# Start-up of the first image pair: group statistics handed to GpSimd, and the pair's own-half stationary weights copied on VectorE

A Trainium2 kernel in raw Bass, reviewed for correctness before it was run.

## The reference

~~~python
import numpy as np
import jax
import jax.numpy as jnp
def _softmax(x, axis=-1):
    return jax.nn.softmax(x, axis=axis)
def _gelu(x):
    return jax.nn.gelu(x, approximate=True)
def _silu(x):
    return jax.nn.silu(x)
def _sigmoid(x):
    return jax.nn.sigmoid(x)
def _layernorm(x, axis=-1, eps=1e-05):
    m = jnp.mean(x, axis=axis, keepdims=True)
    v = jnp.var(x, axis=axis, keepdims=True)
    return (x - m) / jnp.sqrt(v + eps)
def _scatter_add(tgt, idx, src, axis=0):
    return tgt.at[idx].add(src)
def _segment_sum(src, seg, n):
    return jax.ops.segment_sum(src, seg, n)
kernel_name = 'mk_conv_preact_d1_conv_nchw256_r4_735293'
def setup_inputs(seed: int=0):
    np.random.seed(seed)
    _w = jnp.asarray
    def _rec_inputs():
        import jax
        import jax.numpy as jnp
        _gk = jax.random.key(seed)
        x = -0.0002091 + 1 * jax.random.normal(jax.random.fold_in(_gk, 1), (32, 64, 56, 56), jnp.float32)
        return x
    x = _rec_inputs()
    def _L0_conv_setup():
        import jax, jax.numpy as jnp
        import numpy as np
        B, CIN, COUT, H, W, K, KH, KW = (32, 64, 64, 56, 56, 4, 3, 3)
        STRIDE, PAD = ((1, 1), [(1, 1), (1, 1)])
        key = jax.random.key(seed)
        ks = jax.random.split(key, 8)
        s_w = 1.0 / np.sqrt(CIN * KH * KW)
        return {'x': jax.random.normal(ks[0], (B, CIN, H, W), jnp.float32), 'weight': jax.random.normal(ks[1], (K, COUT, CIN, KH, KW), jnp.float32) * s_w, 'bias': jax.random.normal(ks[2], (K, COUT), jnp.float32) * s_w, 'fc1_w': jax.random.normal(ks[3], (K, CIN), jnp.float32) / np.sqrt(CIN), 'fc1_b': jax.random.normal(ks[4], (K,), jnp.float32) * 0.01, 'fc2_w': jax.random.normal(ks[5], (K, K), jnp.float32) / np.sqrt(K), 'fc2_b': jax.random.normal(ks[6], (K,), jnp.float32) * 0.01}
    _L0_conv_all = _L0_conv_setup()
    _L0_conv_in = {k: v for k, v in _L0_conv_all.items() if k in ('weight', 'bias', 'fc1_w', 'fc1_b', 'fc2_w', 'fc2_b')}
    del _L0_conv_all
    return {'x': x, 'L0_conv_weight': _L0_conv_in['weight'], 'L0_conv_bias': _L0_conv_in['bias'], 'L0_conv_fc1_w': _L0_conv_in['fc1_w'], 'L0_conv_fc1_b': _L0_conv_in['fc1_b'], 'L0_conv_fc2_w': _L0_conv_in['fc2_w'], 'L0_conv_fc2_b': _L0_conv_in['fc2_b']}
def reference(x, L0_conv_weight, L0_conv_bias, L0_conv_fc1_w, L0_conv_fc1_b, L0_conv_fc2_w, L0_conv_fc2_b):
    import jax
    import jax.numpy as jnp
    def _L0_conv_ref(x, weight, bias, fc1_w, fc1_b, fc2_w, fc2_b):
        import jax, jax.numpy as jnp
        import numpy as np
        B, CIN, COUT, H, W, K, KH, KW = (32, 64, 64, 56, 56, 4, 3, 3)
        STRIDE, PAD = ((1, 1), [(1, 1), (1, 1)])
        pooled = x.mean(axis=(2, 3))
        a = jax.nn.relu(jnp.einsum('bc,kc->bk', pooled, fc1_w) + fc1_b)
        att = jax.nn.softmax(jnp.einsum('bk,jk->bj', a, fc2_w) + fc2_b, axis=1)
        agg_w = jnp.einsum('bk,koihw->boihw', att, weight)
        agg_b = att @ bias
        def conv_one(xi, wi):
            return jax.lax.conv_general_dilated(xi[None], wi, window_strides=STRIDE, padding=PAD, dimension_numbers=('NCHW', 'OIHW', 'NCHW'))[0]
        out = jax.vmap(conv_one)(x, agg_w)
        return out + agg_b[:, :, None, None]
    def _gn(v, G=32, eps=1e-05):
        B_, C_, H_, W_ = v.shape
        g = v.reshape(B_, G, C_ // G, H_, W_)
        m = jnp.mean(g, axis=(2, 3, 4), keepdims=True)
        s = jnp.var(g, axis=(2, 3, 4), keepdims=True)
        return ((g - m) / jnp.sqrt(s + eps)).reshape(v.shape)
    def _ln_c(v, eps=1e-06):
        m = jnp.mean(v, axis=1, keepdims=True)
        s = jnp.var(v, axis=1, keepdims=True)
        return (v - m) / jnp.sqrt(s + eps)
    def _ln_t(v, eps=1e-05):
        m = jnp.mean(v, axis=-1, keepdims=True)
        s = jnp.var(v, axis=-1, keepdims=True)
        return (v - m) / jnp.sqrt(s + eps)
    def _to_tokens(v):
        B_, C_, H_, W_ = v.shape
        return v.reshape(B_, C_, H_ * W_).transpose(0, 2, 1)
    def _from_tokens(t, like):
        B_, C_, H_, W_ = like.shape
        return t.transpose(0, 2, 1).reshape(B_, C_, H_, W_)
    x = x + _L0_conv_ref(_gn(x), L0_conv_weight, L0_conv_bias, L0_conv_fc1_w, L0_conv_fc1_b, L0_conv_fc2_w, L0_conv_fc2_b)
    return x
_drawn_inputs = setup_inputs
def setup_inputs(seed=0):
    import zlib
    import numpy as np
    out = dict(_drawn_inputs(seed))
    spreads = {}
    factors = {'L0_conv_bias': 3.014,
     'L0_conv_fc1_w': 8.0,
     'L0_conv_fc1_b': 8.0,
     'L0_conv_fc2_w': 8.0,
     'L0_conv_fc2_b': 8.0}
    for name, (base, spread) in spreads.items():
        noise = np.random.default_rng([zlib.crc32(name.encode()), seed]).standard_normal(out[name].shape)
        drawn = base * np.exp(spread * noise) if base else spread * noise
        out[name] = jnp.asarray(drawn.astype(out[name].dtype))
    for name, factor in factors.items():
        out[name] = (out[name] * factor).astype(out[name].dtype)
    return out
~~~

## The kernel before

This version passed the check below.

~~~python
import concourse.bass as bass
from concourse import mybir
from concourse.alu_op_type import AluOpType as ALU
from contextlib import ExitStack
B, C, H, W, K, TAPS = 32, 64, 56, 56, 4, 9
PAIRS = B // 2
P = 2 * C
PIX = H * W
PW = W + 2
PAD = (H + 2) * PW
ROWS = 8
GROUPS = H // ROWS
GN = ROWS * W
SPLIT = PAD // 2
TOP = 4 * GN
TAP_ORDER = (0, 1, 2, 6, 8, 3, 4, 5, 7)
CENTRE = TAP_ORDER.index(4)
LO_TAPS = 5
XSCALE = 512.0
WLIMIT = 32000.0
EPS = 1e-5
FC1, BIAS, B1, FC2, B2 = 0, K, 2 * K, 3 * K, 3 * K + K * K
SMALL = B2 + K
TOP_BANKS = 3
EARLY_BANKS, LATE_BANKS = range(2), range(2, GROUPS)
W_SEM = 16 * 8
H_SEM = 16 * 4
L_SEM = 16 * 2
O_SEM = 16 * 2
def dynamic_conv(nc, x, w_t, small, out):
    fp32, fp16 = mybir.dt.float32, mybir.dt.float16
    ACT, AX = mybir.ActivationFunctionType, mybir.AxisListType
    x_d = x.rearrange("(p i) c h w -> p (i c) (h w)", i=2)
    out_d = out.rearrange("(p i) c h w -> p (i c) (h w)", i=2)
    ctx = ExitStack()
    with ctx:
        def sb(name, shape, dt=fp32):
            return ctx.enter_context(nc.sbuf_tensor(name, shape, dt))
        def sem(name):
            return ctx.enter_context(nc.semaphore(name))
        x_sb = [sb(f"x{i}", [P, PIX]) for i in range(2)]
        o_sb = [sb(f"o{i}", [P, PIX]) for i in range(2)]
        xh = sb("xh", [P, PAD], fp16)
        xl = sb("xl", [P, PAD], fp16)
        LOW, BELOW, RIGHT = range(3)
        mov = [[sb(f"mov{i}{m}", [P, 3, PAD], fp16) for m in range(2)] for i in range(2)]
        w_sb = sb("w_sb", [P, K, TAPS * C])
        mix = sb("mix", [P, TAPS * C])
        wh = sb("wh", [P, TAPS * C], fp16)
        wl = sb("wl", [P, TAPS * C], fp16)
        st_hi = [[sb(f"st_hi{i}{m}", [P, TAPS * C], fp16) for m in range(2)] for i in range(2)]
        st_lo = [[sb(f"st_lo{i}{m}", [P, LO_TAPS * C], fp16) for m in range(2)] for i in range(2)]
        small_sb = sb("small_sb", [P, SMALL])
        group = sb("group", [P, P])
        image = sb("image", [P, P])
        ones = sb("ones", [P, P])
        eye = sb("eye", [P, C])
        CONSTS = (EPS, -0.5, 1.5, XSCALE, -XSCALE)
        consts = sb("consts", [P, len(CONSTS)])
        warm = sb("warm", [P, 1])
        spare = sb("spare", [P, 1])
        wpart = sb("wpart", [P, 1])
        wmax = sb("wmax", [P, 1])
        stats = sb("stats", [P, GROUPS, 6])
        mv = sb("mv", [P, 2])
        dev = sb("dev", [P, 1])
        dev2 = sb("dev2", [P, 1])
        gvar = sb("gvar", [P, 1])
        pooled = sb("pooled", [P, 1])
        noff = sb("noff", [P, 1])
        var = sb("var", [P, 1])
        root = sb("root", [P, 1])
        newton = sb("newton", [P, 4])
        rstd = sb("rstd", [P, 1])
        sums = sb("sums", [P, K + 1])
        hid = sb("hid", [P, K])
        prod = sb("prod", [P, K, K])
        logit = sb("logit", [P, K])
        logit_b = sb("logit_b", [P, K])
        nmax = sb("nmax", [P, 1])
        ex = sb("ex", [P, K])
        exsum = sb("exsum", [P, 1])
        rsum = sb("rsum", [P, 1])
        bprod = sb("bprod", [P, K])
        bsum = sb("bsum", [P, 1])
        wrange = sb("wrange", [P, 1])
        wrecip = sb("wrecip", [P, 1])
        gm = [sb(f"gm{i}", [P, 2]) for i in range(2)]
        att = [sb(f"att{i}", [P, K]) for i in range(2)]
        std = [sb(f"std{i}", [P, 1]) for i in range(2)]
        xsc = [sb(f"xsc{i}", [P, 1]) for i in range(2)]
        xof = [sb(f"xof{i}", [P, 1]) for i in range(2)]
        wsc = [sb(f"wsc{i}", [P, 1]) for i in range(2)]
        par = [sb(f"par{i}", [P, 2]) for i in range(2)]
        out_par = [sb(f"out_par{i}", [P, 2]) for i in range(2)]
        acc = [ctx.enter_context(nc.psum_tensor(f"acc{t}", [P, 512], fp32)) for t in range(GROUPS)]
        tiny = ctx.enter_context(nc.psum_tensor("tiny", [P, 512], fp32))
        s_const = sem("s_const")
        s_sel = sem("s_sel")
        s_warm = sem("s_warm")
        s_zero = sem("s_zero")
        s_wpart = sem("s_wpart")
        s_wmax = sem("s_wmax")
        x_top = [sem(f"x_top{i}") for i in range(2)]
        x_bot = [sem(f"x_bot{i}") for i in range(2)]
        dch = sem("dch")
        s_stats = sem("s_stats")
        s_var = sem("s_var")
        s_root = sem("s_root")
        gch = sem("gch")
        s_mv = sem("s_mv")
        s_gm = sem("s_gm")
        s_gcopy = sem("s_gcopy")
        pch = sem("pch")
        s_norm = sem("s_norm")
        s_sums = sem("s_sums")
        s_fc1 = sem("s_fc1")
        s_logit = sem("s_logit")
        s_exp = sem("s_exp")
        s_par = sem("s_par")
        s_part = sem("s_part")
        s_mix = sem("s_mix")
        s_wh = sem("s_wh")
        s_wl = sem("s_wl")
        s_xn = sem("s_xn")
        s_xh = sem("s_xh")
        s_xl = sem("s_xl")
        s_same = sem("s_same")
        w_in = [sem(f"w_in{i}") for i in range(2)]
        h_in = [sem(f"h_in{i}") for i in range(2)]
        l_in = [sem(f"l_in{i}") for i in range(2)]
        act_same = sem("act_same")
        same_top = sem("same_top")
        h_top = sem("h_top")
        l_top = sem("l_top")
        s_own = sem("s_own")
        s_conv = sem("s_conv")
        s_outp = sem("s_outp")
        s_res = sem("s_res")
        stored = [sem(f"stored{i}") for i in range(2)]
        def const(value):
            n = CONSTS.index(value)
            return consts[:, n:n + 1]
        def plane(t):
            return t.rearrange("p (r c) -> p r c", c=PW)
        def inner(t, half):
            r0 = half * H // 2
            return plane(t)[:, 1 + r0:1 + r0 + H // 2, 1:1 + W]
        def rows_of(t, half):
            return t.rearrange("p (r c) -> p r c", c=W)[:, half * H // 2:(half + 1) * H // 2, :]
        halves = (slice(0, C), slice(C, P))
        block = ctx.enter_context(nc.Block())
        @block.sync
        def _(sp):
            def load_top(p, i):
                sp.dma_start(x_sb[i][:, 0:TOP], x_d[p, :, 0:TOP]).then_inc(x_top[i], 16)
            def load_bottom(p, i):
                sp.dma_start(x_sb[i][:, TOP:PIX], x_d[p, :, TOP:PIX]).then_inc(x_bot[i], 16)
            def load(p, i):
                load_top(p, i)
                load_bottom(p, i)
            def spread_high_weights(p, i):
                sp.wait_ge(s_wh, p + 1)
                for m in range(2):
                    for half in halves:
                        sp.dma_start(st_hi[i][m][half, :], wh[halves[m], :]).then_inc(w_in[i], 16)
            def spread_low_weights(p, i):
                sp.wait_ge(s_wl, p + 1)
                for m in range(2):
                    own, other = halves[m], halves[1 - m]
                    sp.dma_start(st_lo[i][m][own, :], wl[own, 0:LO_TAPS * C]).then_inc(w_in[i], 16)
                    sp.dma_start(st_lo[i][m][other, 0:(LO_TAPS - 1) * C],
                                 wl[own, LO_TAPS * C:TAPS * C]).then_inc(w_in[i], 16)
            def send_high(i, start, stop, signal):
                for kind, shift in ((BELOW, PW), (RIGHT, 1)):
                    for m in range(2):
                        own, other = halves[m], halves[1 - m]
                        first = max(start - shift, 0)
                        sp.dma_start(mov[i][m][other, kind, first:stop - shift],
                                     xh[own, first + shift:stop]).then_inc(signal, 16)
            def send_low(i, start, stop, signal):
                for m in range(2):
                    own, other = halves[m], halves[1 - m]
                    sp.dma_start(mov[i][m][other, LOW, start:stop], xl[own, start:stop]).then_inc(signal, 16)
            def spread_high(p, i, free):
                sp.wait_ge(s_xh, 2 * (p + 1))
                if free:
                    sp.wait_ge(s_conv, GROUPS * (p - 1))
                send_high(i, 0, PAD, h_in[i])
            def spread_low(p, i):
                sp.wait_ge(s_xl, 2 * (p + 1))
                send_low(i, 0, PAD, l_in[i])
            def store_top(p, i):
                sp.wait_ge(s_res, GROUPS * p + TOP // GN)
                sp.dma_start(out_d[p, :, 0:TOP], o_sb[i][:, 0:TOP]).then_inc(stored[i], 16)
            def store_bottom(p, i):
                sp.wait_ge(s_res, GROUPS * (p + 1))
                sp.dma_start(out_d[p, :, TOP:PIX], o_sb[i][:, TOP:PIX]).then_inc(stored[i], 16)
            def step(p, i, more):
                spread_high(p, i, True)
                spread_high_weights(p, i)
                spread_low(p, i)
                spread_low_weights(p, i)
                if more:
                    load(p + 2, i)
                store_top(p - 1, 1 - i)
                store_bottom(p - 1, 1 - i)
            load(0, 0)
            sp.dma_start(small_sb[:], small).then_inc(s_const, 16)
            for half in halves:
                sp.dma_start(w_sb[half, :, :], w_t).then_inc(s_const, 16)
            load(1, 1)
            sp.wait_ge(s_xh, 1)
            send_high(0, 0, SPLIT, h_top)
            sp.wait_ge(s_wh, 1)
            for m in range(2):
                sp.dma_start(st_hi[0][m][halves[1 - m], :], wh[halves[m], :]).then_inc(w_in[0], 16)
            sp.wait_ge(s_xl, 1)
            send_low(0, 0, SPLIT, l_top)
            spread_low_weights(0, 0)
            sp.wait_ge(s_xh, 2)
            send_high(0, SPLIT, PAD, h_in[0])
            sp.wait_ge(s_xl, 2)
            send_low(0, SPLIT, PAD, l_in[0])
            load(2, 0)
            spread_high(1, 1, False)
            spread_high_weights(1, 1)
            spread_low(1, 1)
            spread_low_weights(1, 1)
            load(3, 1)
            store_top(0, 0)
            store_bottom(0, 0)
            with sp.Fori(1, PAIRS // 2 - 1) as q:
                step(2 * q, 0, True)
                step(2 * q + 1, 1, True)
            step(PAIRS - 2, 0, False)
            step(PAIRS - 1, 1, False)
            store_top(PAIRS - 1, 1)
            for t in range(TOP // GN, GROUPS):
                sp.wait_ge(s_res, GROUPS * (PAIRS - 1) + t + 1)
                bank = slice(t * GN, (t + 1) * GN)
                sp.dma_start(out_d[PAIRS - 1, :, bank], o_sb[1][:, bank]).then_inc(stored[1], 16)
            sp.wait_ge(stored[0], O_SEM * PAIRS // 2)
            sp.wait_ge(stored[1], O_SEM * PAIRS // 2 + 16 * (GROUPS - 1 - TOP // GN))
        @block.gpsimd
        def _(pool):
            nc.gpsimd.memset(group[:], 0.5)
            nc.gpsimd.memset(image[:], 1.0)
            nc.gpsimd.memset(ones[:], 1.0)
            nc.gpsimd.memset(eye[:], 0.0)
            for n, value in enumerate(CONSTS):
                last = nc.gpsimd.memset(consts[:, n:n + 1], value)
            last.then_inc(s_sel, 1)
            pool.wait_ge(s_sel, 1)
            pairs_of = group[:].rearrange("k (g j) -> k g j", j=2)
            nc.gpsimd.affine_select(out=pairs_of, in_=pairs_of, compare_op=ALU.is_ge, fill=0.0, base=0,
                                    pattern=[[-2, P // 2], [0, 2]], channel_multiplier=1).then_inc(s_sel, 1)
            pool.wait_ge(s_sel, 2)
            nc.gpsimd.affine_select(out=pairs_of, in_=pairs_of, compare_op=ALU.is_ge, fill=0.0, base=1,
                                    pattern=[[2, P // 2], [0, 2]], channel_multiplier=-1).then_inc(s_sel, 1)
            low = image[:, 0:C]
            nc.gpsimd.affine_select(out=low, in_=low, compare_op=ALU.is_ge, fill=0.0, base=C - 1,
                                    pattern=[[0, C]], channel_multiplier=-1)
            high = image[:, C:P]
            nc.gpsimd.affine_select(out=high, in_=high, compare_op=ALU.is_ge, fill=0.0, base=-C,
                                    pattern=[[0, C]], channel_multiplier=1)
            nc.gpsimd.affine_select(out=eye[:], in_=eye[:], compare_op=ALU.not_equal, fill=1.0, base=0,
                                    pattern=[[-1, C]], channel_multiplier=1).then_inc(s_sel, 1)
            pool.wait_ge(s_sel, 4)
            nc.gpsimd.affine_select(out=eye[:], in_=eye[:], compare_op=ALU.not_equal, fill=1.0, base=-C,
                                    pattern=[[-1, C]], channel_multiplier=1).then_inc(s_sel, 1)
            CHAIN = 12
            FIRST = 3
            def link(n, ins):
                ins.then_inc(pch, 1)
                pool.wait_ge(pch, n)
            def group_stats(p, i):
                n = CHAIN * (p - FIRST)
                tt = nc.gpsimd.tensor_tensor
                pool.wait_ge(s_gcopy, p - FIRST + 1)
                link(n + 1, tt(dev[:], mv[:, 0:1], gm[i][:, 0:1], ALU.subtract))
                link(n + 2, tt(dev2[:], dev[:], dev[:], ALU.mult))
                link(n + 3, tt(gvar[:], dev2[:], gm[i][:, 1:2], ALU.add))
                link(n + 4, tt(var[:], gvar[:], const(EPS), ALU.add))
                link(n + 5, tt(root[:], var[:], const(-0.5), ALU.pow))
                link(n + 6, tt(newton[:, 0:1], root[:], root[:], ALU.mult))
                link(n + 7, tt(newton[:, 1:2], newton[:, 0:1], var[:], ALU.mult))
                link(n + 8, tt(newton[:, 2:3], newton[:, 1:2], const(-0.5), ALU.mult))
                link(n + 9, tt(newton[:, 3:4], newton[:, 2:3], const(1.5), ALU.add))
                link(n + 10, tt(rstd[:], root[:], newton[:, 3:4], ALU.mult))
                tt(std[i][:], var[:], rstd[:], ALU.mult)
                tt(sums[:, K:K + 1], var[:], rstd[:], ALU.mult)
                tt(xsc[i][:], rstd[:], const(XSCALE), ALU.mult)
                link(n + 11, tt(pooled[:], dev[:], rstd[:], ALU.mult))
                tt(sums[:, 0:K], small_sb[:, FC1:FC1 + K], pooled[:].to_broadcast([P, K]),
                   ALU.mult).then_inc(s_sums, 1)
                link(n + 12, tt(noff[:], gm[i][:, 0:1], const(-XSCALE), ALU.mult))
                tt(xof[i][:], noff[:], rstd[:], ALU.mult).then_inc(s_norm, 1)
            pool.wait_ge(s_const, 16 * 3)
            def first_root(p):
                pool.wait_ge(s_var, p + 1)
                nc.gpsimd.tensor_tensor(root[:], var[:], const(-0.5), ALU.pow).then_inc(s_root, 1)
            first_root(0)
            pool.wait_ge(s_wpart, 1)
            nc.gpsimd.partition_all_reduce(wmax[:], wpart[:], P, bass.bass_isa.ReduceOp.max).then_inc(s_wmax, 1)
            pool.wait_ge(s_wh, 1)
            for m in range(2):
                nc.gpsimd.tensor_copy(st_hi[0][m][halves[m], :], wh[halves[m], :]).then_inc(s_own, 1)
            pool.wait_ge(s_own, 2)
            nc.gpsimd.memset(spare[:], 0.0).then_inc(w_in[0], 16 * 2)
            first_root(1)
            first_root(2)
            group_stats(FIRST, 1)
            with pool.Fori(2, PAIRS // 2) as q:
                group_stats(2 * q, 0)
                group_stats(2 * q + 1, 1)
        @block.vector
        def _(dve):
            GROUP_LINKS = 7
            LINKS = 11
            def link(n, ins):
                ins.then_inc(dch, 1)
                dve.wait_ge(dch, n)
            def channel_stats(i, nth, banks=range(GROUPS)):
                for t in banks:
                    if t == 0:
                        dve.wait_ge(x_top[i], 16 * nth)
                    if t == TOP // GN:
                        dve.wait_ge(x_bot[i], 16 * nth)
                    last = nc.vector.bn_stats(stats[:, t, :], x_sb[i][:, t * GN:(t + 1) * GN])
                if t == GROUPS - 1:
                    last.then_inc(s_stats, 1)
            def channel_moments():
                nc.vector.bn_aggr(mv[:], stats[:]).then_inc(s_mv, 1)
            def group_stats(p, i):
                n = GROUP_LINKS * p
                dve.wait_ge(s_gm, p + 1)
                def glink(k, ins):
                    ins.then_inc(gch, 1)
                    dve.wait_ge(gch, n + k)
                glink(1, nc.vector.tensor_copy(gm[i][:], tiny[:, 0:2]))
                glink(2, nc.vector.tensor_tensor(dev[:], mv[:, 0:1], gm[i][:, 0:1], ALU.subtract))
                glink(3, nc.vector.scalar_tensor_tensor(out=gvar[:], in0=dev[:], scalar=dev[:], in1=gm[i][:, 1:2],
                                                        op0=ALU.mult, op1=ALU.add))
                nc.vector.tensor_scalar(var[:], gvar[:], EPS, None, ALU.add).then_inc(s_var, 1)
                dve.wait_ge(s_root, p + 1)
                glink(4, nc.vector.scalar_tensor_tensor(out=newton[:, 0:1], in0=root[:], scalar=root[:], in1=var[:],
                                                        op0=ALU.mult, op1=ALU.mult))
                glink(5, nc.vector.tensor_scalar(newton[:, 1:2], newton[:, 0:1], -0.5, 1.5, ALU.mult, ALU.add))
                glink(6, nc.vector.tensor_tensor(rstd[:], root[:], newton[:, 1:2], ALU.mult))
                nc.vector.tensor_tensor(sums[:, K:K + 1], var[:], rstd[:], ALU.mult)
                glink(7, nc.vector.tensor_tensor(pooled[:], dev[:], rstd[:], ALU.mult))
                nc.vector.tensor_scalar(sums[:, 0:K], small_sb[:, FC1:FC1 + K], pooled[:], None,
                                        ALU.mult).then_inc(s_sums, 1)
                nc.vector.tensor_scalar(xsc[i][:], rstd[:], XSCALE, None, ALU.mult)
                nc.vector.tensor_scalar(xof[i][:], gm[i][:, 0:1], -XSCALE, rstd[:], ALU.mult,
                                        ALU.mult).then_inc(s_norm, 1)
                nc.vector.tensor_tensor(std[i][:], var[:], rstd[:], ALU.mult)
            def logits(p, i, first=False):
                n = LINKS * p
                dve.wait_ge(s_fc1, p + 1)
                link(n + 1, nc.vector.tensor_tensor(hid[:], tiny[:, 2:2 + K], small_sb[:, B1:B1 + K], ALU.add))
                fc2 = small_sb[:, FC2:FC2 + K * K].rearrange("p (j k) -> p j k", k=K)
                link(n + 2, nc.vector.scalar_tensor_tensor(
                    out=prod[:], in0=hid[:].unsqueeze(1).to_broadcast([P, K, K]), scalar=0.0, in1=fc2,
                    op0=ALU.max, op1=ALU.mult))
                link(n + 3, nc.vector.tensor_reduce(logit[:], prod[:], AX.X, ALU.add))
                link(n + 4, nc.vector.tensor_tensor(logit_b[:], logit[:], small_sb[:, B2:B2 + K], ALU.add))
                nc.vector.tensor_reduce(nmax[:], logit_b[:], AX.X, ALU.max, negate=True).then_inc(s_logit, 1)
                if first:
                    dve.wait_ge(s_wmax, 1)
                link(n + 5, nc.vector.tensor_scalar(wrange[:], tiny[:, 2 + K:3 + K], wmax[:], None, ALU.add))
                link(n + 6, nc.vector.reciprocal(wrecip[:], wrange[:]))
                nc.vector.tensor_scalar(wsc[i][:], wrecip[:], WLIMIT, None, ALU.mult)
                nc.vector.tensor_scalar(par[i][:, 0:1], wrange[:], 1.0 / (WLIMIT * XSCALE), None, ALU.mult)
            def softmax(p, i):
                n = LINKS * p
                dve.wait_ge(s_exp, p + 1)
                link(n + 7, nc.vector.tensor_reduce(exsum[:], ex[:], AX.X, ALU.add))
                link(n + 8, nc.vector.reciprocal(rsum[:], exsum[:]))
                link(n + 9, nc.vector.tensor_scalar(att[i][:], ex[:], rsum[:], None, ALU.mult))
                link(n + 10, nc.vector.tensor_tensor(bprod[:], att[i][:], small_sb[:, BIAS:BIAS + K], ALU.mult))
                link(n + 11, nc.vector.tensor_reduce(bsum[:], bprod[:], AX.X, ALU.add))
                nc.vector.tensor_tensor(par[i][:, 1:2], bsum[:], gm[i][:, 0:1], ALU.add).then_inc(s_par, 1)
            def mixture(p, i):
                for k in range(K):
                    share = dict(out=mix[:], in0=w_sb[:, k, :])
                    if k == 0:
                        last = nc.vector.tensor_scalar(**share, scalar1=att[i][:, 0:1], scalar2=None, op0=ALU.mult)
                    else:
                        last = nc.vector.scalar_tensor_tensor(**share, scalar=att[i][:, k:k + 1], in1=mix[:],
                                                              op0=ALU.mult, op1=ALU.add)
                    last.then_inc(s_part, 1)
                    dve.wait_ge(s_part, K * p + k + 1)
                centre = mix[:, CENTRE * C:(CENTRE + 1) * C]
                nc.vector.scalar_tensor_tensor(out=centre, in0=eye[:], scalar=std[i][:], in1=centre,
                                               op0=ALU.mult, op1=ALU.add).then_inc(s_mix, 1)
            def low_weights(p, i, before):
                dve.wait_ge(s_wh, p + 1)
                if before is not None:
                    dve.wait_ge(w_in[1 - i], W_SEM * before)
                nc.vector.scalar_tensor_tensor(out=wl[:], in0=mix[:], scalar=wsc[i][:], in1=wh[:],
                                               op0=ALU.mult, op1=ALU.subtract).then_inc(s_wl, 1)
            def low_inputs(p, i, before, parts=range(2)):
                if before is not None:
                    dve.wait_ge(l_in[1 - i], L_SEM * before)
                for half in parts:
                    dve.wait_ge(s_xn, 2 * p + half + 1)
                    dve.wait_ge(s_xh, 2 * p + half + 1)
                    nc.vector.tensor_tensor(inner(xl, half), rows_of(x_sb[i], half),
                                            inner(xh, half), ALU.subtract).then_inc(s_xl, 1)
            def keep_params(p, i, free):
                dve.wait_ge(s_par, p + 1)
                if free:
                    dve.wait_ge(s_res, GROUPS * (p - 1))
                nc.vector.tensor_copy(out_par[i][:], par[i][:]).then_inc(s_outp, 1)
            def copy_high(p, i, kind, free, part=slice(0, PAD), signal=s_same, amount=1):
                if free:
                    dve.wait_ge(s_conv, GROUPS * (p - 1))
                for m in range(2):
                    own = halves[m]
                    last = nc.vector.tensor_copy(mov[i][m][own, kind, part].bitcast(fp32),
                                                 xh[own, part].bitcast(fp32))
                last.then_inc(signal, amount)
            def step(p, i, before, nth=None, free=True, more=True):
                if more:
                    dve.wait_ge(s_stats, p + 2)
                keep_params(p, i, free)
                if more:
                    channel_moments()
                mixture(p, i)
                low_inputs(p, i, before)
                copy_high(p, i, BELOW, free)
                low_weights(p, i, before)
                if more:
                    logits(p + 1, 1 - i)
                copy_high(p, i, RIGHT, free)
                copy_high(p, i, LOW, free)
                if more:
                    softmax(p + 1, 1 - i)
                if nth is not None:
                    channel_stats(i, nth)
            nc.vector.memset(warm[:], 0.0).then_inc(s_warm, 1)
            nc.vector.memset(xh[:].bitcast(fp32), 0.0)
            nc.vector.memset(xl[:].bitcast(fp32), 0.0)
            for i in range(2):
                for m in range(2):
                    last = nc.vector.memset(st_lo[i][m][halves[1 - m], (LO_TAPS - 1) * C:LO_TAPS * C], 0.0)
            last.then_inc(s_zero, 1)
            channel_stats(0, 1)
            dve.wait_ge(s_stats, 1)
            channel_moments()
            dve.wait_ge(s_const, 16 * 3)
            group_stats(0, 0)
            channel_stats(1, 1, EARLY_BANKS)
            nc.vector.tensor_reduce(wpart[:], w_sb[:], AX.XY, ALU.max,
                                    apply_absolute_value=True).then_inc(s_wpart, 1)
            logits(0, 0, first=True)
            softmax(0, 0)
            mixture(0, 0)
            low_inputs(0, 0, None, (0,))
            low_weights(0, 0, None)
            for kind in (BELOW, RIGHT):
                copy_high(0, 0, kind, False, slice(0, SPLIT), same_top)
            channel_stats(1, 1, LATE_BANKS)
            dve.wait_ge(s_stats, 2)
            channel_moments()
            low_inputs(0, 0, None, (1,))
            group_stats(1, 1)
            keep_params(0, 0, False)
            logits(1, 1)
            copy_high(0, 0, BELOW, False, slice(SPLIT, PAD), amount=3)
            softmax(1, 1)
            keep_params(1, 1, False)
            mixture(1, 1)
            dve.wait_ge(l_top, L_SEM)
            low_inputs(1, 1, 1)
            copy_high(1, 1, BELOW, False)
            low_weights(1, 1, 1)
            copy_high(1, 1, RIGHT, False, amount=2)
            channel_stats(0, 2)
            dve.wait_ge(s_stats, 3)
            channel_moments()
            group_stats(2, 0)
            logits(2, 0)
            softmax(2, 0)
            channel_stats(1, 2)
            with dve.Fori(1, PAIRS // 2 - 1) as q:
                step(2 * q, 0, q, q + 2)
                step(2 * q + 1, 1, q + 1, q + 2)
            step(PAIRS - 2, 0, PAIRS // 2 - 1)
            step(PAIRS - 1, 1, PAIRS // 2, more=False)
        @block.scalar
        def _(act):
            def normalise(p, i, parts=range(2)):
                act.wait_ge(s_norm, p + 1)
                for half in parts:
                    v = rows_of(x_sb[i], half)
                    nc.scalar.activation(v, v, ACT.Identity, bias=xof[i][:], scale=xsc[i][:]).then_inc(s_xn, 1)
            def high_weights(p, i, before):
                act.wait_ge(s_mix, p + 1)
                if before is not None:
                    act.wait_ge(w_in[1 - i], W_SEM * before)
                nc.scalar.activation(wh[:], mix[:], ACT.Copy, scale=wsc[i][:]).then_inc(s_wh, 1)
            def high_inputs(p, i, before):
                if before is not None:
                    act.wait_ge(s_same, 3 * p)
                    act.wait_ge(h_in[1 - i], H_SEM * before)
                for half in range(2):
                    act.wait_ge(s_xn, 2 * p + half + 1)
                    nc.scalar.activation(inner(xh, half), rows_of(x_sb[i], half), ACT.Copy).then_inc(s_xh, 1)
            def high_from_x(i, half):
                act.wait_ge(s_norm, 1)
                nc.scalar.activation(inner(xh, half), rows_of(x_sb[i], half), ACT.Identity,
                                     bias=xof[i][:], scale=xsc[i][:]).then_inc(s_xh, 1)
            def copy_high(i, kind, part):
                act.wait_ge(s_xh, 2 * (i + 1))
                for m in range(2):
                    own = halves[m]
                    last = nc.scalar.activation(mov[i][m][own, kind, part], xh[own, part], ACT.Copy)
                last.then_inc(act_same, 1)
            def group_copy(p, i):
                act.wait_ge(s_gm, p + 1)
                nc.scalar.activation(gm[i][:], tiny[:, 0:2], ACT.Copy).then_inc(s_gcopy, 1)
            def exponentials(p):
                act.wait_ge(s_logit, p + 1)
                nc.scalar.activation(ex[:], logit_b[:], ACT.Exp, bias=nmax[:]).then_inc(s_exp, 1)
            def results(p, i, t, before):
                if t == 0:
                    act.wait_ge(s_outp, p + 1)
                    if before is not None:
                        act.wait_ge(stored[i], O_SEM * before)
                act.wait_ge(s_conv, GROUPS * p + t + 1)
                nc.scalar.activation(o_sb[i][:, t * GN:(t + 1) * GN], acc[t][:, 0:GN], ACT.Identity,
                                     bias=out_par[i][:, 1:2], scale=out_par[i][:, 0:1]).then_inc(s_res, 1)
            def step(p, i, before, res_before=None, more=True):
                def out(*banks):
                    for t in banks:
                        results(p - 1, 1 - i, t, res_before)
                out(0)
                if more:
                    group_copy(p + 1, 1 - i)
                high_weights(p, i, before)
                out(1, 2)
                if more:
                    normalise(p + 1, 1 - i)
                out(3)
                if more:
                    exponentials(p + 1)
                out(4, 5)
                if more:
                    high_inputs(p + 1, 1 - i, before + 1 if i == 0 else before)
                out(6)
            act.wait_ge(s_warm, 1)
            nc.scalar.activation(warm[:], warm[:], ACT.Exp)
            act.wait_ge(s_zero, 1)
            high_from_x(0, 0)
            exponentials(0)
            normalise(0, 0, (0,))
            high_from_x(0, 1)
            act.wait_ge(s_xh, 2)
            normalise(0, 0, (1,))
            high_weights(0, 0, None)
            copy_high(0, LOW, slice(0, SPLIT))
            copy_high(0, RIGHT, slice(SPLIT, PAD))
            copy_high(0, LOW, slice(SPLIT, PAD))
            normalise(1, 1, (0,))
            exponentials(1)
            normalise(1, 1, (1,))
            act.wait_ge(same_top, 2)
            act.wait_ge(act_same, 3)
            act.wait_ge(h_top, H_SEM)
            high_inputs(1, 1, 1)
            high_weights(1, 1, 1)
            results(0, 0, 0, None)
            copy_high(1, LOW, slice(0, PAD))
            for t in range(1, GROUPS):
                results(0, 0, t, None)
            normalise(2, 0, (0,))
            exponentials(2)
            normalise(2, 0, (1,))
            high_inputs(2, 0, 1)
            step(2, 0, 1)
            with act.Fori(1, PAIRS // 2 - 1) as q:
                step(2 * q + 1, 1, q + 1, q)
                step(2 * q + 2, 0, q + 1, q)
            step(PAIRS - 1, 1, PAIRS // 2, PAIRS // 2 - 1, more=False)
            for t in range(GROUPS):
                results(PAIRS - 1, 1, t, PAIRS // 2 - 1)
        @block.tensor
        def _(pe):
            def group_means(p):
                pe.wait_ge(s_mv, p + 1)
                nc.tensor.matmul(tiny[:, 0:2], group[:], mv[:], start=True, stop=True).then_inc(s_gm, 1)
            def image_sums(p):
                pe.wait_ge(s_sums, p + 1)
                nc.tensor.matmul(tiny[:, 2:3 + K], image[:], sums[:], start=True, stop=True).then_inc(s_fc1, 1)
            def convolve(p, i, t, nth, free, top=False):
                if free:
                    pe.wait_ge(s_res, GROUPS * (p - 1) + t + 1)
                blocks = [(st_lo, n, BELOW, 0, n) for n in range(3)]
                blocks += [(st_lo, 3, RIGHT, 2, 0), (st_lo, 4, LOW, 2, 2)]
                blocks += [(st_hi, n, LOW, tap // 3, tap % 3) for n, tap in enumerate(TAP_ORDER)]
                for n, (st, slot, kind, kh, kw) in enumerate(blocks):
                    if t == 0 and kind != blocks[n - 1][2]:
                        ready = (BELOW, RIGHT, LOW).index(kind) + 1
                        if top:
                            pe.wait_ge(*((act_same, 1) if kind == LOW else (same_top, ready)))
                        else:
                            pe.wait_ge(s_same, 3 * p + ready)
                        if kind == LOW:
                            pe.wait_ge(*((l_top, L_SEM) if top else (l_in[i], L_SEM * nth)))
                    for m in range(2):
                        r0 = t * ROWS + kh
                        last = nc.tensor.matmul(acc[t][halves[m], 0:GN], st[i][m][:, slot * C:(slot + 1) * C],
                                                plane(mov[i][m][:, kind, :])[:, r0:r0 + ROWS, kw:kw + W],
                                                start=n == 0, stop=n == len(blocks) - 1)
                last.then_inc(s_conv, 1)
            def step(p, i, nth, free=True, visits=((1, group_means, 2), (3, image_sums, 2))):
                pe.wait_ge(w_in[i], W_SEM * nth)
                pe.wait_ge(h_in[i], H_SEM * nth)
                for t in range(GROUPS):
                    convolve(p, i, t, nth, free)
                    for bank, sums_of, ahead in visits:
                        if t == bank:
                            sums_of(p + ahead)
            pe.wait_ge(s_sel, 5)
            group_means(0)
            image_sums(0)
            group_means(1)
            pe.wait_ge(w_in[0], W_SEM)
            pe.wait_ge(h_top, H_SEM)
            for t in range(TOP_BANKS):
                convolve(0, 0, t, 1, False, top=True)
                if t == 0:
                    image_sums(1)
            pe.wait_ge(h_in[0], H_SEM)
            pe.wait_ge(l_in[0], L_SEM)
            pe.wait_ge(s_same, 3)
            pe.wait_ge(act_same, 3)
            for t in range(TOP_BANKS, GROUPS):
                convolve(0, 0, t, 1, False)
            group_means(2)
            pe.wait_ge(act_same, 4)
            step(1, 1, 1, visits=((0, image_sums, 1), (3, group_means, 2), (5, image_sums, 2)))
            with pe.Fori(1, PAIRS // 2 - 1) as q:
                step(2 * q, 0, q + 1)
                step(2 * q + 1, 1, q + 1)
            step(PAIRS - 2, 0, PAIRS // 2, visits=())
            step(PAIRS - 1, 1, PAIRS // 2, visits=())
def kernel(x, L0_conv_weight, L0_conv_bias, L0_conv_fc1_w, L0_conv_fc1_b, L0_conv_fc2_w, L0_conv_fc2_b):
    import numpy as np
    import concourse.bacc as bacc
    from concourse.bass_utils import run_bass_kernel_spmd
    w = np.asarray(L0_conv_weight).reshape(K, C, C, TAPS)[..., list(TAP_ORDER)]
    arrays = {
        "x": np.ascontiguousarray(x),
        "w_t": np.ascontiguousarray(w.transpose(2, 0, 3, 1).reshape(C, K, TAPS * C)),
        "small": np.ascontiguousarray(np.concatenate([
            np.tile(np.asarray(L0_conv_fc1_w).T, (2, 1)),
            np.tile(np.asarray(L0_conv_bias).T, (2, 1)),
            np.tile(np.asarray(L0_conv_fc1_b)[None], (P, 1)),
            np.tile(np.asarray(L0_conv_fc2_w).reshape(1, K * K), (P, 1)),
            np.tile(np.asarray(L0_conv_fc2_b)[None], (P, 1)),
        ], axis=1)),
    }
    nc = bacc.Bacc("TRN2", target_bir_lowering=False, num_devices=1)
    ins = [nc.dram_tensor(n, a.shape, mybir.dt.from_np(a.dtype), kind="ExternalInput").ap()
           for n, a in arrays.items()]
    out = nc.dram_tensor("out", (B, C, H, W), mybir.dt.float32, kind="ExternalOutput").ap()
    dynamic_conv(nc, *ins, out)
    r = run_bass_kernel_spmd(nc, [arrays], core_ids=[0])
    return r.results[0]["out"]
~~~

## The change

The change shortens the prologue before the first convolution. Pair 0's group statistics now run on GpSimd through the chain the later pairs already use, fed by a ScalarE copy of the group means. VectorE meanwhile reduces the weights and starts on pair 1's statistics. The halves of pair 0's `st_hi` and `st_lo` that stay on their own partitions are copied by VectorE as fp32 words, so only the cross-partition halves travel by DMA.

~~~diff
--- before.py
+++ after.py
@@ -57,9 +57,8 @@
         eye = sb("eye", [P, C])
         CONSTS = (EPS, -0.5, 1.5, XSCALE, -XSCALE)
         consts = sb("consts", [P, len(CONSTS)])
         warm = sb("warm", [P, 1])
-        spare = sb("spare", [P, 1])
         wpart = sb("wpart", [P, 1])
         wmax = sb("wmax", [P, 1])
         stats = sb("stats", [P, GROUPS, 6])
         mv = sb("mv", [P, 2])
@@ -132,9 +131,8 @@
         act_same = sem("act_same")
         same_top = sem("same_top")
         h_top = sem("h_top")
         l_top = sem("l_top")
-        s_own = sem("s_own")
         s_conv = sem("s_conv")
         s_outp = sem("s_outp")
         s_res = sem("s_res")
         stored = [sem(f"stored{i}") for i in range(2)]
@@ -214,11 +212,14 @@
             send_high(0, 0, SPLIT, h_top)
             sp.wait_ge(s_wh, 1)
             for m in range(2):
                 sp.dma_start(st_hi[0][m][halves[1 - m], :], wh[halves[m], :]).then_inc(w_in[0], 16)
+            sp.wait_ge(s_wl, 1)
+            for m in range(2):
+                sp.dma_start(st_lo[0][m][halves[1 - m], 0:(LO_TAPS - 1) * C],
+                             wl[halves[m], LO_TAPS * C:TAPS * C]).then_inc(w_in[0], 16)
             sp.wait_ge(s_xl, 1)
             send_low(0, 0, SPLIT, l_top)
-            spread_low_weights(0, 0)
             sp.wait_ge(s_xh, 2)
             send_high(0, SPLIT, PAD, h_in[0])
             sp.wait_ge(s_xl, 2)
             send_low(0, SPLIT, PAD, l_in[0])
@@ -269,16 +270,16 @@
             pool.wait_ge(s_sel, 4)
             nc.gpsimd.affine_select(out=eye[:], in_=eye[:], compare_op=ALU.not_equal, fill=1.0, base=-C,
                                     pattern=[[-1, C]], channel_multiplier=1).then_inc(s_sel, 1)
             CHAIN = 12
-            FIRST = 3
+            BY_DVE = 2
             def link(n, ins):
                 ins.then_inc(pch, 1)
                 pool.wait_ge(pch, n)
-            def group_stats(p, i):
-                n = CHAIN * (p - FIRST)
+            def group_stats(p, i, before):
+                n = CHAIN * before
                 tt = nc.gpsimd.tensor_tensor
-                pool.wait_ge(s_gcopy, p - FIRST + 1)
+                pool.wait_ge(s_gcopy, before + 1)
                 link(n + 1, tt(dev[:], mv[:, 0:1], gm[i][:, 0:1], ALU.subtract))
                 link(n + 2, tt(dev2[:], dev[:], dev[:], ALU.mult))
                 link(n + 3, tt(gvar[:], dev2[:], gm[i][:, 1:2], ALU.add))
                 link(n + 4, tt(var[:], gvar[:], const(EPS), ALU.add))
@@ -296,25 +297,20 @@
                    ALU.mult).then_inc(s_sums, 1)
                 link(n + 12, tt(noff[:], gm[i][:, 0:1], const(-XSCALE), ALU.mult))
                 tt(xof[i][:], noff[:], rstd[:], ALU.mult).then_inc(s_norm, 1)
             pool.wait_ge(s_const, 16 * 3)
-            def first_root(p):
-                pool.wait_ge(s_var, p + 1)
+            def take_root(p):
+                pool.wait_ge(s_var, p)
                 nc.gpsimd.tensor_tensor(root[:], var[:], const(-0.5), ALU.pow).then_inc(s_root, 1)
-            first_root(0)
+            group_stats(0, 0, 0)
             pool.wait_ge(s_wpart, 1)
             nc.gpsimd.partition_all_reduce(wmax[:], wpart[:], P, bass.bass_isa.ReduceOp.max).then_inc(s_wmax, 1)
-            pool.wait_ge(s_wh, 1)
-            for m in range(2):
-                nc.gpsimd.tensor_copy(st_hi[0][m][halves[m], :], wh[halves[m], :]).then_inc(s_own, 1)
-            pool.wait_ge(s_own, 2)
-            nc.gpsimd.memset(spare[:], 0.0).then_inc(w_in[0], 16 * 2)
-            first_root(1)
-            first_root(2)
-            group_stats(FIRST, 1)
+            take_root(1)
+            take_root(2)
+            group_stats(3, 1, 1)
             with pool.Fori(2, PAIRS // 2) as q:
-                group_stats(2 * q, 0)
-                group_stats(2 * q + 1, 1)
+                group_stats(2 * q, 0, 2 * q - BY_DVE)
+                group_stats(2 * q + 1, 1, 2 * q + 1 - BY_DVE)
         @block.vector
         def _(dve):
             GROUP_LINKS = 7
             LINKS = 11
@@ -332,9 +328,9 @@
                     last.then_inc(s_stats, 1)
             def channel_moments():
                 nc.vector.bn_aggr(mv[:], stats[:]).then_inc(s_mv, 1)
             def group_stats(p, i):
-                n = GROUP_LINKS * p
+                n = GROUP_LINKS * (p - 1)
                 dve.wait_ge(s_gm, p + 1)
                 def glink(k, ins):
                     ins.then_inc(gch, 1)
                     dve.wait_ge(gch, n + k)
@@ -342,9 +338,9 @@
                 glink(2, nc.vector.tensor_tensor(dev[:], mv[:, 0:1], gm[i][:, 0:1], ALU.subtract))
                 glink(3, nc.vector.scalar_tensor_tensor(out=gvar[:], in0=dev[:], scalar=dev[:], in1=gm[i][:, 1:2],
                                                         op0=ALU.mult, op1=ALU.add))
                 nc.vector.tensor_scalar(var[:], gvar[:], EPS, None, ALU.add).then_inc(s_var, 1)
-                dve.wait_ge(s_root, p + 1)
+                dve.wait_ge(s_root, p)
                 glink(4, nc.vector.scalar_tensor_tensor(out=newton[:, 0:1], in0=root[:], scalar=root[:], in1=var[:],
                                                         op0=ALU.mult, op1=ALU.mult))
                 glink(5, nc.vector.tensor_scalar(newton[:, 1:2], newton[:, 0:1], -0.5, 1.5, ALU.mult, ALU.add))
                 glink(6, nc.vector.tensor_tensor(rstd[:], root[:], newton[:, 1:2], ALU.mult))
@@ -400,8 +396,15 @@
                 if before is not None:
                     dve.wait_ge(w_in[1 - i], W_SEM * before)
                 nc.vector.scalar_tensor_tensor(out=wl[:], in0=mix[:], scalar=wsc[i][:], in1=wh[:],
                                                op0=ALU.mult, op1=ALU.subtract).then_inc(s_wl, 1)
+            def own_weights():
+                dve.wait_ge(s_wl, 1)
+                for m in range(2):
+                    own = halves[m]
+                    for st, source, columns in ((st_hi, wh, TAPS * C), (st_lo, wl, LO_TAPS * C)):
+                        nc.vector.tensor_copy(st[0][m][own, 0:columns].bitcast(fp32),
+                                              source[own, 0:columns].bitcast(fp32)).then_inc(w_in[0], 16)
             def low_inputs(p, i, before, parts=range(2)):
                 if before is not None:
                     dve.wait_ge(l_in[1 - i], L_SEM * before)
                 for half in parts:
@@ -450,17 +453,18 @@
             channel_stats(0, 1)
             dve.wait_ge(s_stats, 1)
             channel_moments()
             dve.wait_ge(s_const, 16 * 3)
-            group_stats(0, 0)
-            channel_stats(1, 1, EARLY_BANKS)
             nc.vector.tensor_reduce(wpart[:], w_sb[:], AX.XY, ALU.max,
                                     apply_absolute_value=True).then_inc(s_wpart, 1)
+            dve.wait_ge(s_mv, 1)
+            channel_stats(1, 1, EARLY_BANKS)
             logits(0, 0, first=True)
             softmax(0, 0)
             mixture(0, 0)
             low_inputs(0, 0, None, (0,))
             low_weights(0, 0, None)
+            own_weights()
             for kind in (BELOW, RIGHT):
                 copy_high(0, 0, kind, False, slice(0, SPLIT), same_top)
             channel_stats(1, 1, LATE_BANKS)
             dve.wait_ge(s_stats, 2)
@@ -553,8 +557,9 @@
                 out(6)
             act.wait_ge(s_warm, 1)
             nc.scalar.activation(warm[:], warm[:], ACT.Exp)
             act.wait_ge(s_zero, 1)
+            group_copy(0, 0)
             high_from_x(0, 0)
             exponentials(0)
             normalise(0, 0, (0,))
             high_from_x(0, 1)
~~~

## The check

The check is the build for the chip, then a run in the instruction-level simulator with its race detector on. The run must end, and the outputs must be finite and agree with the reference within bounds. The ways it can end:

A. it passes
B. a data race: two accesses to the same memory (SBUF, PSUM or DRAM) that nothing orders, a PSUM bank conflict among them
C. a semaphore race: a wait that different increments can meet, or an increment or clear that is not ordered with a wait and can change what the wait sees
D. deadlock or hang: instructions wait on each other for ever, whether the build finds the cycle, the simulator stops, or the run times out
E. NaN or inf turns up in an output or on the way
F. wrong values: finite, but they differ from the reference by more than the check allows
G. a read of memory that was never written or still holds another tile's data, or an access out of bounds
H. the build refuses the kernel: no space, an operand or instruction that the hardware rules do not allow, or a check of the builder such as low-precision accumulation
I. the chip stops the program with an error

## The review, before the run

**`w_in[0]`, pair 0.** `W_SEM` is 128. The sync queue now issues two `st_hi` and two `st_lo` DMAs, which gives 64. `own_weights` makes four copies of 16 each, another 64. All 128 are needed, so no subset can meet the wait in PE, in `high_weights(1, 1, 1)` or in `low_weights(1, 1, 1)`. Pair 2's eight DMAs start only after `s_wh >= 3`. ScalarE reaches that count after its own wait for 128, so the increments cannot mix. The old code also mixed DMA and compute increments on this semaphore.

**Stationary contents.**
- The own half of `st_hi[0][m]` takes `wh[halves[m]]`, and the other half gets the same rows by DMA.
- The own half of `st_lo[0][m]` takes columns 0:320 of `wl`. The other half takes `wl[halves[m], 320:576]` into 0:256, and 256:320 was zeroed before `s_zero`.
- Every byte is written, the DVE and DMA partitions are disjoint, and the layout matches `spread_low_weights`.
- `wh` is visible to VectorE through `dve.wait_ge(s_wh, p + 1)` in `low_weights`, and `wl` through `dve.wait_ge(s_wl, 1)`.
- Both sources are overwritten for pair 1 only after `w_in[0]` reaches 128, which includes these copies.

**Bitcast copies.** 576 and 320 fp16 columns are 288 and 160 whole fp32 words. `WLIMIT` keeps the fp16 exponent below 31, so no pair looks like an fp32 NaN or infinity. Pairs that look like fp32 denormals already occur in `mov` (column 56 beside the zero pad), and that copy passed.

**GpSimd chain counts.**
- `before` is 0 for pair 0, 1 for pair 3, and `p - 2` from pair 4.
- ScalarE's `group_copy` runs for pairs 0, 3, 4 to 15, so `s_gcopy` reaches 1, 2, 3 and so on up to 14. Each wait is `before + 1`.
- `pch` starts at 0, 12, 24 and ends at 168.
- `s_var` and `s_root` now count only pairs 1 and 2, with waits of 1 and 2. `gch` starts at `7 * (p - 1)`, which is 0 for pair 1.

**Scratch shared by GpSimd (pair 0) and VectorE (pair 1).** These are `mv`, `dev`, `gvar`, `var`, `root`, `newton`, `rstd`, `pooled` and `sums`. GpSimd's `s_sums` releases PE `image_sums(0)`, and `s_fc1` releases VectorE's `logits(0, 0)`, all before the second `channel_moments`. The trailing GpSimd read of `rstd` for `xof` signals `s_norm`. ScalarE waits on that before `exponentials(0)`, and `softmax(0, 0)` waits on `s_exp`. VectorE's `group_stats(1, 1)` follows both. The same path orders the `s_sums` and `s_norm` increments of the two engines. `std[0]` and `gm[0]` reach VectorE through `s_fc1`.

**`stats` reuse.** Without `group_stats(0, 0)`, VectorE could rewrite `stats` while `bn_aggr` reads it. The new `dve.wait_ge(s_mv, 1)` before `channel_stats(1, 1, EARLY_BANKS)` closes this.

**`tiny` bank.** ScalarE reads columns 0:2 after `s_gm >= 1`. PE writes the bank again only after `s_sums`, which follows `s_gcopy`. `group_means(1)` needs `s_mv >= 2`, which comes after VectorE's reads in `logits(0, 0)`. No two engines overlap on the bank.

**Deadlock.** The chain runs `s_mv`, PE, ScalarE `group_copy(0, 0)`, GpSimd, PE, VectorE. ScalarE needs only `s_warm` and `s_zero` first. GpSimd needs `s_const`. VectorE signals `s_wpart` before it waits on `s_wmax`. The sync queue waits on `s_wl` before `s_xl`; VectorE raises both without waiting on that queue's later work. Pair 1's `s_fc1` needs the first bank, whose waits are all met by work already ahead of it.

**Names and numerics.** `spare`, `s_own`, `FIRST` and `first_root` have no remaining use. Pair 0 uses the same Newton step as the later pairs.

The least trusted place is the handover of scratch from GpSimd to VectorE, since it rests on transitive ordering through PE and ScalarE. Each link was found.

A 93%, B 2%, C 2%, D 1%, E 0.3%, F 0.7%, G 0.4%, H 0.5%, I 0.1%

Forecast: A

## The result

The version passed the check.

## Why

The version passed. No earlier failing try of this change is shown, and no run with one of its lines left out. The reasons below come from reading the code together with that one pass. The slips are not run.

**`w_in[0]` for pair 0.** PE waits with `pe.wait_ge(w_in[0], W_SEM)`, which is 128. Four DMAs at 16 give 64, and the four copies in `own_weights` at 16 give the other 64. Since 128 is everything issued for this pair, no subset can satisfy the wait. Pair 2's DMAs on the same semaphore need `s_wh` at 3, which ScalarE reaches only after its own wait for 128. Had the copies raised it by 1, the total would be 68. PE would then wait for ever on 128 and never reach `image_sums(1)`. VectorE would stop behind it on `s_fc1` in `logits(1, 1)`, and ScalarE on `s_logit` in `exponentials(1)`.

**Sources of the copies.** `own_weights` opens with `dve.wait_ge(s_wl, 1)`, and `low_weights` has already waited on `s_wh`. Both sources are overwritten for pair 1 only behind `w_in[1 - i], W_SEM * before`, so the copies have finished by then.

**Renumbered chains.** GpSimd now handles pairs 0 and 3 to 15, which is 14 chains. `before` runs from 0 to 13, `s_gcopy` reaches 14, and `pch` ends at 168. VectorE handles pairs 1 and 2, so `s_var`, `s_root` and `gch` start their counts at pair 1. Suppose the old `dve.wait_ge(s_root, p + 1)` had stayed. VectorE, in `group_stats(1, 1)`, would wait for 2 after `take_root(1)` had given 1. `take_root(2)`, next on GpSimd, would wait for `s_var` at 2. VectorE raises that only in `group_stats(2, 0)`, later in its own code, so both would stop.

**Scratch that changes engine.** GpSimd uses `mv`, `dev`, `var`, `rstd` and `sums` for pair 0, and VectorE writes them for pair 1.
- Most of this is covered by `s_sums`, PE's `image_sums(0)`, `s_fc1`, and VectorE's wait in `logits(0, 0)`.
- The last GpSimd read, `tt(xof[i][:], noff[:], rstd[:], ALU.mult)`, comes after the `s_sums` increment, so that path does not cover it.
- It signals `s_norm`. ScalarE waits there in `high_from_x(0, 0)` before `exponentials(0)`, and VectorE waits on `s_exp` in `softmax(0, 0)`. A second path goes through the `s_xh` wait in `low_inputs`.
- Both paths come before `group_stats(1, 1)`. The call also carries an order of its own: VectorE writes `rstd` after `dve.wait_ge(s_root, p)`, and `take_root(1)`, which meets that wait, follows the read in GpSimd's order.

**`stats`.** The old order waited on `s_gm` between `bn_aggr` and the next `bn_stats`. With pair 0's VectorE statistics gone, `dve.wait_ge(s_mv, 1)` supplies that order. Whether the check would have complained without it is not settled.

**`tiny`.** ScalarE's read in `group_copy(0, 0)` signals `s_gcopy`, which GpSimd needs before `s_sums` can let PE write the bank again.

**Values.** The fp32 views hold whole words: 288 for `wh` and 160 for `wl`. A pair cannot form an fp32 infinity or NaN, because `WLIMIT` holds the fp16 exponent field below 31. The outputs agreed with the reference. The run does not show how close they were or whether the change saves time.

## On a chip

The DMA page of the Trainium skill ("DMA: Bandwidth & Descriptors") advises a dedicated semaphore for DMA, while `w_in[0]` mixes DMA increments with VectorE increments of 16; the full count adds up in the code, but the page also wants the semaphore at 0 at first DMA use, nothing in the code holds the copies back until the first of these DMAs is issued, and no chip run is shown. `own_weights` copies fp16 pairs through fp32 views, and a pair whose upper half is zero or very small can read as an fp32 subnormal. Nothing shown says whether the chip's plain fp32 copy keeps those bits.

## The review in hindsight

The forecast of A was right. The deciding step was the handover of scratch from GpSimd to VectorE. The review did not stop at `s_sums`; it noticed that "The trailing GpSimd read of `rstd` for `xof` signals `s_norm`" and followed that signal through `exponentials(0)` and `s_exp` to `softmax(0, 0)`. It could have added the path through `low_inputs` and the wait on `s_root` inside `group_stats(1, 1)`, which make the order sturdier than stated.

The semaphore totals were worked with real numbers: 64 plus 64 against 128, 14 chains ending at 168, and `s_var` and `s_root` at 1 and 2.

One remark rests on thin ground. For subnormal fp32 patterns it cites the copies into `mov` that passed. That supports a simulator pass but says nothing of the chip. It also did not say that residuals in `wl` can form such patterns too.

## What to carry to other kernels

When work for one trip moves to another engine, recount every semaphore whose numbering included that trip, on both engines, and check the first wait of each. Then find the last read of each shared scratch buffer on the old side; it may come after the increment that releases the main consumer and need a path of its own. The Trainium skill's DMA page asks for a dedicated semaphore for DMA. Where increments of sync-queue DMAs and of compute share one all the same, as on `w_in[0]` here, check that each wait asks for the full total of everything issued so far, since that page says an intermediate value does not tell which bytes have landed, and that no later increment can start before that total is reached.
